# A change to a kernel

A Trainium2 kernel in raw Bass. Each change is traced through the code before it is run; then its result is given, and at the end why.

## The inputs

The reference program's inputs, by name, type and shape:

~~~text
x: float32 [32, 128, 128]
ctx_1024: float32 [32, 128, 128]
L0_xattn_Wq: float32 [128, 128]
L0_xattn_bq: float32 [128]
L0_xattn_Wk: float32 [128, 128]
L0_xattn_bk: float32 [128]
L0_xattn_Wv: float32 [128, 128]
L0_xattn_bv: float32 [128]
L0_xattn_Wo: float32 [128, 128]
L0_xattn_bo: float32 [128]
L0_ffn_gate_w: float32 [8, 128]
L0_ffn_gate_b: float32 [8]
L0_ffn_up_w: float32 [8, 408, 128]
L0_ffn_up_b: float32 [8, 408]
L0_ffn_gp_w: float32 [8, 408, 128]
L0_ffn_gp_b: float32 [8, 408]
L0_ffn_down_w: float32 [8, 128, 408]
L0_ffn_down_b: float32 [8, 128]
L1_xattn_Wq: float32 [128, 128]
L1_xattn_bq: float32 [128]
L1_xattn_Wk: float32 [128, 128]
L1_xattn_bk: float32 [128]
L1_xattn_Wv: float32 [128, 128]
L1_xattn_bv: float32 [128]
L1_xattn_Wo: float32 [128, 128]
L1_xattn_bo: float32 [128]
L1_ffn_wg: float32 [8, 128]
L1_ffn_w1: float32 [8, 256, 128]
L1_ffn_w3: float32 [8, 256, 128]
L1_ffn_w2: float32 [8, 128, 256]
~~~

## The kernel

This version passes the check below. Parts that the changes do not touch are left out, as marked.

~~~python
from contextlib import ExitStack
import concourse.bass as bass
from concourse import mybir
F32 = mybir.dt.float32
# ... lines 5 to 10 stand in the diff
HEADS = 16
HD = D // HEADS
QUADS = 4
GROUPS = HEADS // QUADS
SLOT = 32
ONES = 3 * HD
EXPERTS = 8
EPS = 1e-5
def need(engine, semaphore, count):
    if not isinstance(count, int) or count > 0:
        engine.wait_ge(semaphore, count)
# ... lines 22 to 45 stand in the diff
                        sp.dma_start(X[:], t["x"].rearrange("b p d -> p b d")).then_inc(loaded, 16)
                        sp.wait_ge(loaded, 16)
                    @block.gpsimd
                    def _(pool):
                        nc.gpsimd.memset(QB[:].bitcast(F32), 0.0)
# ... lines 51 to 59 stand in the diff
                half = inner.enter_context(nc.sbuf_tensor(f"half_{tag}", [P, 3, B], F32))
                stats_done = inner.enter_context(nc.semaphore(f"stats_done_{tag}"))
                aggr_done = inner.enter_context(nc.semaphore(f"aggr_done_{tag}"))
                eps_done = inner.enter_context(nc.semaphore(f"eps_done_{tag}"))
                with nc.Block() as block:
                    @block.vector
                    def _(dve):
                        with dve.Fori(0, B) as b:
                            nc.vector.bn_stats(stats[:, b, :], X[:, b, :]).then_inc(stats_done, 1)
                        dve.wait_ge(stats_done, B)
                        V = nc.vector
# ... lines 71 to 82 left out
                    def _(pool):
                        pool.wait_ge(aggr_done, 6)
                        nc.gpsimd.tensor_scalar(rstd[:], rstd[:], 1.0, EPS, ALU.mult,
                                                ALU.add).then_inc(eps_done, 1)
                        pool.wait_ge(eps_done, 1)
                        nc.gpsimd.tensor_tensor(rstd[:], rstd[:], minus_half[:], ALU.pow)
        def attention(layer):
            tag = f"L{layer}"
            scale = (1.0 / D ** 0.5) if layer == 0 else HD ** -0.5
            with ExitStack() as inner:
                def isb(name, shape, dtype=F32):
                    return inner.enter_context(nc.sbuf_tensor(f"{name}_{tag}", shape, dtype))
                def sem(name):
                    return inner.enter_context(nc.semaphore(f"{name}_{tag}"))
# ... lines 97 to 107 left out
                XN = isb("XN", [P, 2, D])
# ... lines 109 to 118 left out
                NM = isb("NM", [P, 2, GROUPS, P])
                MX = isb("MX", [P, 2, HEADS])
                E = isb("E", [P, GROUPS, QUADS, P])
                OS = isb("OS", [P, 2, GROUPS, P])
# ... lines 123 to 125 left out
                bank_t, bank_q, bank_k, bank_o = banks[0], banks[1], banks[2], banks[7]
                bank_s, bank_st = banks[3:5], banks[5:7]
                params_in = sem("params_in")
# ... lines 129 to 132 left out
                xn_ready, xb_ready = sem("xn_ready"), sem("xb_ready")
                t_done, xct_ready = sem("t_done"), sem("xct_ready")
# ... lines 135 to 142 left out
                out_done, x_done = sem("out_done"), sem("x_done")
                N_PARAMS = 10
                def pipeline(engine, step):
                    for n in range(-2, 4):
                        step(n, n % 4)
                    with engine.Fori(0, (B - 8) // 4) as j:
                        for r in range(4):
                            step(4 * j + 4 + r, r)
                    for n in range(B - 4, B + 3):
                        step(n, n % 4)
                def exists(n, ahead):
                    return not isinstance(n, int) or 0 <= n + ahead < B
# ... lines 155 to 158 left out
                with nc.Block() as block:
# ... lines 160 to 172 left out
                        def step(n, r):
                            p, q = r % 2, 1 - r % 2
                            if exists(n, 1):
                                sp.wait_ge(k_ready, n + 2)
                                spread(KB, KS[:, (r + 1) % 4, :, :], q, kb_in)
                            if exists(n, -1):
                                sp.wait_ge(qa_ready, n)
                                spread(QB, QA[:, q, :, :], q, qb_in)
                            if exists(n, 2) and exists(n, 4):
                                sp.wait_ge(t_done, n + 3)
                                sp.dma_start(C[:, p, :], t["ctx"][n + 4]).then_inc(ctx_in[p], 16)
# ... lines 184 to 305 left out
                    def _(act):
# ... lines 307 to 313 left out
                        def step(n, r):
                            p, q = r % 2, 1 - r % 2
                            if exists(n, 1):
                                for bank, Z, b, done, ready, used in ((bank_k, ZK, bk, k_done, zk_ready, k_ready),
# ... lines 318 to 320 left out
                                    for g in range(GROUPS):
                                        ins = nc.scalar.activation(Z[:, q, g, :], bank[:, P * g:P * g + P], ACT.Identity,
                                                                   bias=b[:, g:g + 1])
# ... lines 324 to 345 left out
                    def _(dve):
# ... lines 347 to 352 left out
                        def step(n, r):
# ... lines 354 to 396 left out
                            if mid:
# ... lines 398 to 401 left out
                                nc.vector.tensor_scalar(high.bitcast(F32R), maxima, -1.0, None, ALU.mult).then_inc(nh_ready, 1)
                                dve.wait_ge(nh_ready, n + 1)
                                nc.vector.scalar_tensor_tensor(NM[:, p, :, ONES + 1:P:SLOT].bitcast(F32R), maxima, -1.0,
                                                               high, ALU.mult, ALU.subtract).then_inc(nm_ready, 1)
                            if exists(n, -3):
                                dve.wait_ge(out_done, n - 2)
                                dve.wait_ge(xb_ready, n - 2)
                                nc.vector.tensor_tensor(X[:, n - 3, :], bank_t[:, 0:P], XB[:, q, :],
                                                        ALU.add).then_inc(x_done, 1)
                        pipeline(dve, step)
# ... lines 412 to 424 stand in the diff
                T2 = isb("T2", [P, B, EXPERTS])
                T3 = isb("T3", [P, B, EXPERTS])
                R1 = isb("R1", [P, B])
# ... lines 428 to 438 stand in the diff
                    with engine.Fori(0, (NCH - 2) // 2) as j:
                        for u in range(2):
                            chunk(2 * j + 2 + u, u)
                with nc.Block() as block:
                    @block.sync
# ... lines 444 to 453 stand in the diff
                        def chunk(c, u):
                            pe.wait_ge(xn_ready, 4 * c + 4)
                            need(pe, xt_ready, c - 1)
                            for k in range(4):
                                mm = nc.tensor.transpose(bank_t[u][:, P * k:P * k + P], XN[:, u, k, :], ident[:])
                            mm.then_inc(t_done, 1)
                        chunks(pe, chunk)
                        pe.wait_ge(xt_ready, NCH)
                        for b in range(B):
# ... lines 463 to 468 stand in the diff
                            act.wait_ge(t_done, c + 1)
                            nc.scalar.activation(XT[:, bass.ds(4 * c, 4), :], bank_t[u][:].rearrange("p (k c) -> p k c", k=4),
                                                 ACT.Copy).then_inc(xt_ready, 1)
# ... lines 472 to 497 stand in the diff
                            then(V.tensor_tensor(T1[:], logits, gate_b[:].unsqueeze(1).to_broadcast([P, B, EXPERTS]), ALU.add))
                        else:
                            then(V.tensor_copy(T1[:], logits))
                        then(V.tensor_reduce(R1[:], T1[:], AX_X, ALU.max))
                        V.tensor_tensor(LG[:], T1[:], wide(R1), ALU.subtract).then_inc(exp_in, 1)
# ... lines 503 to 510 left out
                        then(V.scalar_tensor_tensor(T2[:], T3[:], 1.0, T2[:], ALU.is_equal, ALU.mult))
                        then(V.scalar_tensor_tensor(PR[:], T2[:], -2.0, T1[:], ALU.mult, ALU.add))
                        then(V.tensor_reduce(V2[:], PR[:], AX_X, ALU.max))
                        then(V.tensor_tensor(LG[:], PR[:], wide(V2), ALU.is_equal))
# ... lines 515 to 668 stand in the diff
                with nc.Block() as block:
                    @block.sync
                    def _(sp):
                        sp.dma_start(t["out"].rearrange("b p d -> p b d"), X[:]).then_inc(stored, 16)
                        sp.wait_ge(stored, 16)
        load_constants()
        for layer in range(2):
            layer_norm_stats(f"A{layer}")
            attention(layer)
# ... lines 678 to 683 stand in the diff
    a = {k: np.asarray(v) for k, v in inputs.items()}
    out = {"x": a["x"], "ctx": a["ctx_1024"]}
    def heads_out(w):
        v = np.zeros((D, GROUPS, QUADS, SLOT), w.dtype)
        for part in range(3):
# ... lines 689 to 692 left out
        for part in range(3):
# ... lines 694 to 712 left out
    out["L0_gateT"] = a["L0_ffn_gate_w"].T
    out["L1_gateT"] = a["L1_ffn_wg"].T
    out["L0_gateB"] = np.broadcast_to(a["L0_ffn_gate_b"], (P, EXPERTS))
# ... lines 716 to 723 stand in the diff
            full[:F] = dT
# ... lines 725 to 732 stand in the diff
    import concourse.bacc as _bacc
    from concourse import mybir as _mybir
    from concourse.bass_utils import run_bass_kernel_spmd as _run
# ... lines 736 to 740 left out
    shape = inputs["x"].shape
# ... lines 742 to 745 left out
~~~

## The check

Each version is built for the chip and then run in the instruction-level simulator with its race detector on. The run must end, and the outputs must be finite and agree with the reference within bounds. A version can fail by a data race, a semaphore race, a deadlock, NaN or inf, wrong values, a read of memory that it has not written, or a refusal by the build. The simulator fills memory that was never written with NaN and refuses most reads of bytes that still belong to an earlier tile. The race detector takes semaphore waits and drains, with what follows from them, as order. Queue order serves between TensorE's matmuls and transposes, except in the row-tile case below; on another engine it does not order a compute instruction's write after an earlier compute instruction's read, whatever the distance. It also counts as data races, when nothing orders them, two engines on one PSUM bank and 32-partition quadrant, reads included; two matmuls from different row tiles of one tiling mode into one bank and quadrant; and two Pool instructions in which different Q7 cores both read or both write the same 16 partitions, the cores being counted from each operand's start partition. A wait on an engine's compute instruction covers its earlier compute instructions. Most reads of SBUF or PSUM bytes last written under another tensor's name are refused, padding included.

## Change 1, to the kernel above

~~~diff
--- before.py
+++ after.py
@@ -5,6 +5,8 @@
 F32R = mybir.dt.float32r
 ALU = mybir.AluOpType
 ACT = mybir.ActivationFunctionType
+BF16 = mybir.dt.bfloat16
+I32 = mybir.dt.int32
 AX_X = mybir.AxisListType.X
 P = 128
 D = 128
@@ -22,24 +24,36 @@
 def build_program(nc, t):
     B = t["x"].shape[0]
     NCH = B // 4
-    CH = 4 * P
+    TOKENS = B * P
+    SUBTILES = 2 * B + EXPERTS
+    TRASH = 2 * TOKENS
+    ROUND = float(2 ** 23)
     with ExitStack() as ctx:
         def sb(name, shape):
             return ctx.enter_context(nc.sbuf_tensor(name, shape, F32))
         banks = [ctx.enter_context(nc.psum_tensor(f"bank{i}", [P, 512], F32)) for i in range(8)]
         X = sb("X", [P, B, D])
-        XT = sb("XT", [D, B, P])
-        comb = sb("comb", [P, B, EXPERTS])
+        weight = sb("weight", [P, 2, B])
         ident = sb("ident", [P, P])
         mean = sb("mean", [P, B])
         rstd = sb("rstd", [P, B])
         minus_half = sb("minus_half", [P, B])
+        earlier = sb("earlier", [P, P])
+        ones = sb("ones", [P, P])
+        count = sb("count", [P, P])
+        count_p = sb("count_p", [P, 1])
+        index = ctx.enter_context(nc.sbuf_tensor("index", [P, 2, SUBTILES], I32))
+        expert_of = ctx.enter_context(nc.sbuf_tensor("expert_of", [P, SUBTILES], I32))
+        xn_rows = nc.dram_tensor("xn_rows", [TOKENS, D], F32, kind="Internal").ap()
+        results = nc.dram_tensor("results", [TRASH + P, D], F32, kind="Internal").ap()
         QB = ctx.enter_context(nc.sbuf_tensor("QB", [P, 2, GROUPS, QUADS, P], F32R))
         KB = ctx.enter_context(nc.sbuf_tensor("KB", [P, 2, GROUPS, QUADS, P], F32R))
         def load_constants():
             with ExitStack() as sems:
                 loaded = sems.enter_context(nc.semaphore("loaded_const"))
                 zeroed = sems.enter_context(nc.semaphore("ident_zeroed"))
+                count_i = sems.enter_context(nc.sbuf_tensor("count_i", [P, P], I32))
+                count_pi = sems.enter_context(nc.sbuf_tensor("count_pi", [P, 1], I32))
                 with nc.Block() as block:
                     @block.sync
                     def _(sp):
@@ -51,9 +65,16 @@
                         nc.gpsimd.memset(KB[:].bitcast(F32), 0.0)
                         nc.gpsimd.memset(minus_half[:], -0.5)
                         nc.gpsimd.memset(ident[:], 0.0).then_inc(zeroed, 1)
-                        pool.wait_ge(zeroed, 1)
+                        nc.gpsimd.memset(ones[:], 1.0).then_inc(zeroed, 1)
+                        nc.gpsimd.iota(count_i[:], [[1, P]], base=0, channel_multiplier=0).then_inc(zeroed, 1)
+                        nc.gpsimd.iota(count_pi[:], [[1, 1]], base=1, channel_multiplier=1).then_inc(zeroed, 1)
+                        pool.wait_ge(zeroed, 4)
                         nc.gpsimd.affine_select(out=ident[:], in_=ident[:], compare_op=ALU.not_equal, fill=1.0,
                                                 base=0, pattern=[[-1, P]], channel_multiplier=1)
+                        nc.gpsimd.affine_select(out=earlier[:], in_=ones[:], compare_op=ALU.is_gt, fill=0.0,
+                                                base=0, pattern=[[1, P]], channel_multiplier=-1)
+                        nc.gpsimd.tensor_copy(count[:], count_i[:])
+                        nc.gpsimd.tensor_copy(count_p[:], count_pi[:])
         def layer_norm_stats(tag):
             with ExitStack() as inner:
                 stats = inner.enter_context(nc.sbuf_tensor(f"stats_{tag}", [P, B, 6], F32))
@@ -412,13 +433,14 @@
         def route(layer):
             tag = f"R{layer}"
             with ExitStack() as inner:
-                def isb(name, shape):
-                    return inner.enter_context(nc.sbuf_tensor(f"{name}_{tag}", shape, F32))
+                def isb(name, shape, dtype=F32):
+                    return inner.enter_context(nc.sbuf_tensor(f"{name}_{tag}", shape, dtype))
                 def sem(name):
                     return inner.enter_context(nc.semaphore(f"{name}_{tag}"))
                 gate = isb("gate", [D, EXPERTS])
                 gate_b = isb("gate_b", [P, EXPERTS])
                 XN = isb("XN", [P, 2, 4, D])
+                XT = isb("XT", [D, B, P])
                 LG = isb("LG", [P, B, EXPERTS])
                 PR = isb("PR", [P, B, EXPERTS])
                 T1 = isb("T1", [P, B, EXPERTS])
@@ -428,11 +450,32 @@
                 V1 = isb("V1", [P, B])
                 V2 = isb("V2", [P, B])
                 KEEP = isb("KEEP", [P, B, EXPERTS])
-                bank_t, bank_l = banks[0:2], banks[2]
+                KEEPB = isb("KEEPB", [P, EXPERTS, B])
+                TOT = isb("TOT", [P, EXPERTS, B])
+                BEFORE = isb("BEFORE", [P, EXPERTS, B])
+                OVER = isb("OVER", [P, EXPERTS, B])
+                EDGE = isb("EDGE", [P, B])
+                tiles_of = isb("tiles_of", [P, EXPERTS])
+                tiles_to = isb("tiles_to", [P, EXPERTS])
+                SLOT_OF = isb("SLOT_OF", [P, 2 * B])
+                HI = isb("HI", [P, 2 * B])
+                LO = isb("LO", [P, 2 * B])
+                AT_LO = isb("AT_LO", [P, 2 * B, P], BF16)
+                AT_HI = isb("AT_HI", [P, 2 * B, SUBTILES], BF16)
+                WHO = isb("WHO", [P, 2 * B, 2, SUBTILES], BF16)
+                IDS = isb("IDS", [P, 2, SUBTILES])
+                UNUSED = isb("UNUSED", [P, SUBTILES])
+                ROW = isb("ROW", [P, 2, SUBTILES])
+                PASTP = isb("PASTP", [P, 1])
+                PAST = isb("PAST", [P, SUBTILES, EXPERTS - 1])
+                bank_t, bank_l, bank_r, bank_n, bank_i = banks[0:2], banks[2], banks[3], banks[4], banks[5]
                 params_in = sem("params_in")
                 xn_ready, t_done, xt_ready = sem("xn_ready"), sem("t_done"), sem("xt_ready")
                 lg_done, chain, exp_in, exp_out = sem("lg_done"), sem("chain"), sem("exp_in"), sem("exp_out")
-                keep_ready = sem("keep_ready")
+                keep_ready, picked, counted, placed = sem("keep_ready"), sem("picked"), sem("counted"), sem("placed")
+                rows_out = [sem("rows_out0"), sem("rows_out1")]
+                lo_ready, hi_ready, who_ready, ids_done = (sem("lo_ready"), sem("hi_ready"),
+                                                                     sem("who_ready"), sem("ids_done"))
                 def chunks(engine, chunk):
                     for c in range(2):
                         chunk(c, c)
@@ -444,10 +487,24 @@
                     def _(sp):
                         sp.dma_start(gate[:], t[f"L{layer}_gateT"]).then_inc(params_in, 16)
                         sp.dma_start(gate_b[:], t["L0_gateB"]).then_inc(params_in, 16)
+                        rows = xn_rows.rearrange("(b p) d -> p b d", p=P)
+                        def chunk(c, u):
+                            sp.wait_ge(xn_ready, 4 * c + 4)
+                            sp.dma_start(rows[:, bass.ds(4 * c, 4), :], XN[:, u, :, :]).then_inc(rows_out[u], 16)
+                        chunks(sp, chunk)
+                        for u in range(2):
+                            sp.wait_ge(rows_out[u], 16 * NCH // 2)
                     @block.gpsimd
                     def _(pool):
                         nc.gpsimd.memset(KEEP[:, :, 1:EXPERTS], 1.0)
                         nc.gpsimd.memset(KEEP[:, :, 0:1], 0.0).then_inc(keep_ready, 1)
+                        nc.gpsimd.memset(KEEPB[:, :, 1:B], 1.0)
+                        nc.gpsimd.memset(KEEPB[:, :, 0:1], 0.0)
+                        nc.gpsimd.tensor_scalar(PASTP[:], count_p[:], 1.0, float(TRASH), ALU.mult, ALU.add)
+                        nc.gpsimd.tensor_scalar(EDGE[:], count[:, 0:B], float(P), None, ALU.mult).then_inc(keep_ready, 1)
+                        pool.wait_ge(hi_ready, 1)
+                        nc.gpsimd.tensor_tensor(WHO[:, :, 1, :], AT_HI[:],
+                                                count[:, 0:2 * B].unsqueeze(2).to_broadcast([P, 2 * B, SUBTILES]), ALU.mult).then_inc(who_ready, 1)
                     @block.tensor
                     def _(pe):
                         pe.wait_ge(params_in, 32)
@@ -463,6 +520,16 @@
                             mm = nc.tensor.matmul(bank_l[:, EXPERTS * b:EXPERTS * b + EXPERTS], XT[:, b, :], gate[:],
                                                   start=True, stop=True)
                         mm.then_inc(lg_done, 1)
+                        pe.wait_ge(picked, 1)
+                        chosen = T2[:].rearrange("p b e -> p (b e)")
+                        nc.tensor.matmul(bank_r[:, 0:B * EXPERTS], earlier[:], chosen, start=True, stop=True)
+                        nc.tensor.matmul(bank_n[:, 0:B * EXPERTS], ones[:], chosen, start=True, stop=True).then_inc(counted, 1)
+                        pe.wait_ge(lo_ready, 2)
+                        pe.wait_ge(who_ready, 2)
+                        for k in range(2 * B):
+                            mm = nc.tensor.matmul(bank_i[:, 0:2 * SUBTILES], AT_LO[:, k, :], WHO[:, k, :, :],
+                                                  start=(k == 0), stop=(k == 2 * B - 1))
+                        mm.then_inc(ids_done, 1)
                     @block.scalar
                     def _(act):
                         def chunk(c, u):
@@ -472,26 +539,30 @@
                         chunks(act, chunk)
                         act.wait_ge(exp_in, 1)
                         nc.scalar.activation(PR[:], LG[:], ACT.Exp).then_inc(exp_out, 1)
+                        act.wait_ge(hi_ready, 1)
+                        nc.scalar.activation(WHO[:, :, 0, :], AT_HI[:], ACT.Copy, scale=count_p[:]).then_inc(who_ready, 1)
                     @block.vector
                     def _(dve):
                         def chunk(c, u):
                             need(dve, t_done, c - 1)
+                            if not isinstance(c, int) or c >= 2:
+                                dve.wait_ge(rows_out[u], (c - u) * 8)
                             for k in range(4):
                                 nc.vector.tensor_scalar(XN[:, u, k, :], X[:, 4 * c + k, :],
                                                         mean[:, bass.ds(4 * c + k, 1)],
                                                         rstd[:, bass.ds(4 * c + k, 1)], ALU.subtract,
                                                         ALU.mult).then_inc(xn_ready, 1)
                         chunks(dve, chunk)
-                        count = [0]
+                        chained = [0]
                         def then(ins):
-                            count[0] += 1
+                            chained[0] += 1
                             ins.then_inc(chain, 1)
-                            dve.wait_ge(chain, count[0])
+                            dve.wait_ge(chain, chained[0])
                         V = nc.vector
                         def wide(a):
                             return a[:].unsqueeze(2).to_broadcast([P, B, EXPERTS])
                         dve.wait_ge(params_in, 32)
-                        dve.wait_ge(keep_ready, 1)
+                        dve.wait_ge(keep_ready, 2)
                         dve.wait_ge(lg_done, 1)
                         logits = bank_l[:, 0:B * EXPERTS].rearrange("p (b e) -> p b e", e=EXPERTS)
                         if layer == 0:
@@ -515,154 +586,260 @@
                         then(V.tensor_tensor_scan(T3[:].rearrange("p b e -> p (b e)"), KEEP[:].rearrange("p b e -> p (b e)"),
                                                   LG[:].rearrange("p b e -> p (b e)"), 0.0, ALU.mult, ALU.add))
                         then(V.scalar_tensor_tensor(LG[:], T3[:], 1.0, LG[:], ALU.is_equal, ALU.mult))
-                        then(V.tensor_tensor(T2[:], T2[:], LG[:], ALU.add))
-                        then(V.tensor_tensor(V1[:], V1[:], V2[:], ALU.add))
+                        then(V.tensor_copy(PR[:], T2[:]))
+                        V.tensor_tensor(T2[:], T2[:], LG[:], ALU.add).then_inc(picked, 1)
+                        then(V.tensor_tensor(R1[:], V1[:], V2[:], ALU.add))
                         if layer == 0:
-                            then(V.tensor_scalar(V1[:], V1[:], 1e-20, None, ALU.add))
-                        then(V.reciprocal(V2[:], V1[:]))
-                        then(V.tensor_tensor(T1[:], T1[:], T2[:], ALU.mult))
-                        then(V.tensor_tensor(comb[:], T1[:], wide(V2), ALU.mult))
+                            then(V.tensor_scalar(R1[:], R1[:], 1e-20, None, ALU.add))
+                        then(V.reciprocal(R1[:], R1[:]))
+                        then(V.tensor_tensor(weight[:, 0, :], V1[:], R1[:], ALU.mult))
+                        then(V.tensor_tensor(weight[:, 1, :], V2[:], R1[:], ALU.mult))
+                        def flat(a):
+                            return a[:].rearrange("p e b -> p (e b)")
+                        def by_expert(bank):
+                            return bank[:, 0:B * EXPERTS].rearrange("p (b e) -> p e b", e=EXPERTS)
+                        def over_batches(a):
+                            return a[:].unsqueeze(2).to_broadcast([P, EXPERTS, B])
+                        dve.wait_ge(counted, 1)
+                        then(V.tensor_copy(TOT[:], by_expert(bank_n)))
+                        then(V.tensor_tensor_scan(flat(BEFORE), flat(KEEPB), flat(TOT), 0.0, ALU.mult, ALU.add))
+                        then(V.tensor_tensor(OVER[:], BEFORE[:, :, B - 1:B].to_broadcast([P, EXPERTS, B]),
+                                             EDGE[:].unsqueeze(1).to_broadcast([P, EXPERTS, B]), ALU.is_gt))
+                        then(V.tensor_reduce(tiles_of[:], OVER[:], AX_X, ALU.add))
+                        then(V.tensor_tensor_scan(tiles_to[:], ones[:, 0:EXPERTS], tiles_of[:], 0.0, ALU.mult, ALU.add))
+                        then(V.tensor_tensor(BEFORE[:], BEFORE[:], TOT[:], ALU.subtract))
+                        then(V.tensor_tensor(tiles_of[:], tiles_to[:], tiles_of[:], ALU.subtract))
+                        then(V.scalar_tensor_tensor(BEFORE[:], over_batches(tiles_of), float(P), BEFORE[:], ALU.mult, ALU.add))
+                        then(V.tensor_tensor(BEFORE[:], BEFORE[:], by_expert(bank_r), ALU.add))
+                        slots = BEFORE[:].rearrange("p e b -> p b e")
+                        then(V.tensor_tensor(PR[:], PR[:], slots, ALU.mult))
+                        then(V.tensor_tensor(LG[:], LG[:], slots, ALU.mult))
+                        then(V.tensor_reduce(SLOT_OF[:, 0:B], PR[:], AX_X, ALU.add))
+                        then(V.tensor_reduce(SLOT_OF[:, B:2 * B], LG[:], AX_X, ALU.add))
+                        then(V.tensor_scalar(HI[:], SLOT_OF[:], 1.0 / P, -(P - 1) / (2.0 * P), ALU.mult, ALU.add))
+                        then(V.tensor_scalar(HI[:], HI[:], ROUND, None, ALU.add))
+                        then(V.tensor_scalar(HI[:], HI[:], ROUND, None, ALU.subtract))
+                        V.scalar_tensor_tensor(LO[:], HI[:], -float(P), SLOT_OF[:], ALU.mult, ALU.add).then_inc(placed, 1)
+                        V.tensor_tensor(AT_HI[:], count[:, 0:SUBTILES].unsqueeze(1).to_broadcast([P, 2 * B, SUBTILES]),
+                                        HI[:].unsqueeze(2).to_broadcast([P, 2 * B, SUBTILES]), ALU.is_equal).then_inc(hi_ready, 1)
+                        dve.wait_ge(placed, 1)
+                        for c in range(2):
+                            half = slice(B * c, B * c + B)
+                            V.tensor_tensor(AT_LO[:, half, :], count[:].unsqueeze(1).to_broadcast([P, B, P]),
+                                            LO[:, half].unsqueeze(2).to_broadcast([P, B, P]), ALU.is_equal).then_inc(lo_ready, 1)
+                        then(V.tensor_tensor(PAST[:], count[:, 0:SUBTILES].unsqueeze(2).to_broadcast([P, SUBTILES, EXPERTS - 1]),
+                                             tiles_to[:, 0:EXPERTS - 1].unsqueeze(1).to_broadcast([P, SUBTILES, EXPERTS - 1]),
+                                             ALU.is_ge))
+                        then(V.tensor_reduce(UNUSED[:], PAST[:], AX_X, ALU.add))
+                        then(V.tensor_copy(expert_of[:], UNUSED[:]))
+                        dve.wait_ge(ids_done, 1)
+                        then(V.tensor_copy(IDS[:], bank_i[:, 0:2 * SUBTILES].rearrange("p (a k) -> p a k", a=2)))
+                        then(V.tensor_scalar(UNUSED[:], IDS[:, 0, :], 0.5, None, ALU.is_lt))
+                        then(V.tensor_scalar(UNUSED[:], UNUSED[:], PASTP[:], -1.0, ALU.mult, ALU.add))
+                        then(V.scalar_tensor_tensor(IDS[:, 0, :], IDS[:, 1, :], float(P), IDS[:, 0, :], ALU.mult, ALU.add))
+                        then(V.tensor_tensor(ROW[:, 1, :], IDS[:, 0, :], UNUSED[:], ALU.add))
+                        then(V.tensor_scalar(ROW[:, 0, :], ROW[:, 1, :], float(TOKENS), -float(TOKENS), ALU.is_ge, ALU.mult))
+                        then(V.tensor_scalar(UNUSED[:], ROW[:, 1, :], float(TRASH), -float(TOKENS), ALU.is_ge, ALU.mult))
+                        then(V.tensor_tensor(ROW[:, 0, :], ROW[:, 0, :], ROW[:, 1, :], ALU.add))
+                        then(V.tensor_tensor(ROW[:, 0, :], ROW[:, 0, :], UNUSED[:], ALU.add))
+                        then(V.tensor_copy(index[:], ROW[:]))
         def experts(layer):
             tag = f"F{layer}"
             tiles, F = (4, 102) if layer == 0 else (2, 128)
+            W = tiles * F
             KD = F + 1 if layer == 0 else F
             with ExitStack() as inner:
-                def isb(name, shape):
-                    return inner.enter_context(nc.sbuf_tensor(f"{name}_{tag}", shape, F32))
+                def isb(name, shape, dtype=F32):
+                    return inner.enter_context(nc.sbuf_tensor(f"{name}_{tag}", shape, dtype))
                 def sem(name):
                     return inner.enter_context(nc.semaphore(f"{name}_{tag}"))
-                gw = isb("gw", [D, EXPERTS, tiles, F])
-                uw = isb("uw", [D, EXPERTS, tiles, F])
+                w_low = isb("w_low", [D, 2, EXPERTS, W], F32R)
+                w_high = isb("w_high", [D, 2, EXPERTS, W], F32R)
                 dw = isb("dw", [KD, EXPERTS, tiles, D])
-                gb = isb("gb", [F, EXPERTS * tiles])
-                ub = isb("ub", [F, EXPERTS * tiles])
-                GS = isb("GS", [P, 2, CH])
-                HP = isb("HP", [P, 2, CH])
-                H = isb("H", [P, 2, tiles, CH])
+                XG = isb("XG", [P, 4, D])
+                XH = isb("XH", [D, 2, P], F32R)
+                XL = isb("XL", [D, 2, P], F32R)
+                GS = isb("GS", [P, 2, W])
+                US = isb("US", [P, 2, W])
+                H = isb("H", [P, 2, W])
+                HT = isb("HT", [P, 2, tiles, P])
+                Y = isb("Y", [P, 4, D])
+                if layer == 0:
+                    bias = isb("bias", [P, 2, EXPERTS, W])
+                    HP = isb("HP", [P, 2, W])
                 params_in, ones_done = sem("params_in"), sem("ones_done")
-                g_done, u_done, gs_ready, hp_ready, h_ready = (sem("g_done"), sem("u_done"), sem("gs_ready"),
-                                                               sem("hp_ready"), sem("h_ready"))
+                high_ready, low_ready = sem("high_ready"), sem("low_ready")
+                xg_in = [sem(f"xg_in{i}") for i in range(4)]
+                y_out = [sem(f"y_out{i}") for i in range(4)]
+                t_done, xh_ready, xl_ready = sem("t_done"), sem("xh_ready"), sem("xl_ready")
+                g_done, u_done, gs_ready, us_ready = sem("g_done"), sem("u_done"), sem("gs_ready"), sem("us_ready")
+                hp_ready, h_ready = sem("hp_ready"), sem("h_ready")
                 if layer == 1:
-                    h_ready = hp_ready
-                y_done, x_done = sem("y_done"), sem("x_done")
-                bank_g, bank_u, bank_y = banks[0:2], banks[2:4], banks[4:6]
-                NT = EXPERTS * tiles
-                n_params = 5 if layer == 0 else 3
+                    h_ready = us_ready
+                ht_done, ht_ready, y_done, y_ready = sem("ht_done"), sem("ht_ready"), sem("y_done"), sem("y_ready")
+                bank_t, bank_ht = banks[0], banks[1]
+                bank_g, bank_u, bank_y = banks[2:4], banks[4:6], banks[6:8]
+                N_PARAMS = 4 if layer == 0 else 3
+                S = SUBTILES
+                def pipeline(engine, step):
+                    for n in range(-1, 8):
+                        step(n, n % 4)
+                    with engine.Fori(0, (S - 12) // 4) as j:
+                        for r in range(4):
+                            step(4 * j + 8 + r, r)
+                    for n in range(S - 4, S + 2):
+                        step(n, n % 4)
+                def exists(n, ahead):
+                    return not isinstance(n, int) or 0 <= n + ahead < S
+                def ring(n, r):
+                    return (n - r) * 4 + 16
                 with nc.Block() as block:
                     @block.sync
                     def _(sp):
-                        sp.dma_start(gw[:], t[f"L{layer}_gpT"]).then_inc(params_in, 16)
-                        sp.dma_start(uw[:], t[f"L{layer}_upT"]).then_inc(params_in, 16)
+                        for i, name in enumerate(("gpT", "upT")):
+                            sp.dma_start(w_low[:, i, :, :].bitcast(F32), t[f"L{layer}_{name}"]).then_inc(params_in, 16)
                         sp.dma_start(dw[:], t[f"L{layer}_downT"]).then_inc(params_in, 16)
                         if layer == 0:
-                            sp.dma_start(gb[:], t["L0_gpB"]).then_inc(params_in, 16)
-                            sp.dma_start(ub[:], t["L0_upB"]).then_inc(params_in, 16)
+                            sp.dma_start(bias[:], t["L0_biasB"]).then_inc(params_in, 16)
                     @block.gpsimd
                     def _(pool):
-                        nc.gpsimd.memset(H[:], 1.0).then_inc(ones_done, 1)
+                        nc.gpsimd.memset(HT[:], 1.0).then_inc(ones_done, 1)
+                        def gather(n):
+                            need(pool, t_done, n - 3)
+                            pool.indirect_dma_start(XG[:, n % 4, :], None, xn_rows,
+                                                    bass.IndirectOffsetOnAxis(index[:, 0, n:n + 1], 0)).then_inc(xg_in[n % 4], 16)
+                        def scatter(n):
+                            pool.wait_ge(y_ready, n + 1)
+                            pool.indirect_dma_start(results, bass.IndirectOffsetOnAxis(index[:, 1, n:n + 1], 0),
+                                                    Y[:, n % 4, :], None).then_inc(y_out[n % 4], 16)
+                        for n in range(S + 3):
+                            if n < S:
+                                gather(n)
+                            if n >= 3 + 3:
+                                scatter(n - 6)
+                        for n in range(S - 3, S):
+                            scatter(n)
+                        for i in range(4):
+                            pool.wait_ge(y_out[i], 16 * S // 4)
                     @block.tensor
                     def _(pe):
-                        pe.wait_ge(params_in, 16 * n_params)
+                        pe.wait_ge(high_ready, 1)
+                        pe.wait_ge(low_ready, 1)
                         pe.wait_ge(ones_done, 1)
-                        def down(c, e, base):
-                            pe.wait_ge(h_ready, base * NT + tiles * (e + 1))
-                            if e >= 2:
-                                pe.wait_ge(x_done, base * EXPERTS + e - 1)
-                            elif not isinstance(base, int) or base:
-                                pe.wait_ge(x_done, base * EXPERTS + e - 1)
-                            for k in range(4):
+                        def step(n, r):
+                            u, v = r % 2, 1 - r % 2
+                            if exists(n, 1):
+                                pe.wait_ge(xg_in[(r + 1) % 4], ring(n + 1, (r + 1) % 4))
+                                need(pe, xl_ready, n + 1)
+                                nc.tensor.transpose(bank_t[:, 0:P], XG[:, (r + 1) % 4, :], ident[:]).then_inc(t_done, 1)
+                            if exists(n, 0):
+                                e = pe.value_load(expert_of[0:1, bass.ds(n, 1)], min_val=0, max_val=EXPERTS - 1)
+                                pe.wait_ge(xl_ready, n + 1)
+                                for i, (bank, free, done) in enumerate(((bank_g[u], gs_ready, g_done),
+                                                                        (bank_u[u], us_ready, u_done))):
+                                    need(pe, free, n - 1)
+                                    for k, (x, w) in enumerate(((XH, w_high), (XL, w_high), (XH, w_low))):
+                                        mm = nc.tensor.matmul(bank[:, 0:W], x[:, u, :], w[:, i, e, :], start=(k == 0), stop=(k == 2))
+                                    mm.then_inc(done, 1)
+                            if exists(n, -2):
+                                e = pe.value_load(expert_of[0:1, bass.ds(n - 2, 1)], min_val=0, max_val=EXPERTS - 1)
+                                pe.wait_ge(ht_ready, n - 1)
+                                need(pe, y_ready, n - 3)
                                 for j in range(tiles):
                                     K = KD if j == 0 else F
-                                    mm = nc.tensor.matmul(bank_y[e % 2][:, P * k:P * k + P],
-                                                          H[0:K, e % 2, j, P * k:P * k + P], dw[0:K, e, j, :],
+                                    mm = nc.tensor.matmul(bank_y[u][:, 0:D], HT[0:K, u, j, :], dw[0:K, e, j, :],
                                                           start=(j == 0), stop=(j == tiles - 1))
-                            mm.then_inc(y_done, 1)
-                        def chunk(c, base):
-                            xs = XT[:, bass.ds(4 * c, 4), :]
-                            for e in range(EXPERTS):
+                                mm.then_inc(y_done, 1)
+                            if exists(n, -1):
+                                pe.wait_ge(h_ready, n)
                                 for j in range(tiles):
-                                    m = e * tiles + j
-                                    first = isinstance(base, int) and base == 0
-                                    if m >= 2 or not first:
-                                        pe.wait_ge(gs_ready, base * NT + m - 1)
-                                    nc.tensor.matmul(bank_g[m % 2][0:F, :], gw[:, e, j, :], xs,
-                                                     start=True, stop=True).then_inc(g_done, 1)
-                                    if m >= 2 or not first:
-                                        pe.wait_ge(hp_ready, base * NT + m - 1)
-                                    nc.tensor.matmul(bank_u[m % 2][0:F, :], uw[:, e, j, :], xs,
-                                                     start=True, stop=True).then_inc(u_done, 1)
-                                if e >= 1:
-                                    down(c, e - 1, base)
-                            down(c, EXPERTS - 1, base)
-                        chunk(0, 0)
-                        with pe.Fori(1, NCH) as c:
-                            chunk(c, c)
+                                    mm = nc.tensor.transpose(bank_ht[0:F, P * j:P * j + P], H[:, v, F * j:F * j + F], ident[:])
+                                mm.then_inc(ht_done, 1)
+                        pipeline(pe, step)
                     @block.scalar
                     def _(act):
-                        if layer == 0:
-                            act.wait_ge(params_in, 16 * n_params)
+                        act.wait_ge(params_in, 16 * N_PARAMS)
                         act.wait_ge(ones_done, 1)
-                        def chunk(c, base):
-                            first = isinstance(base, int) and base == 0
-                            for m in range(NT + 1):
-                                if m < NT:
-                                    act.wait_ge(g_done, base * NT + m + 1)
-                                    if m >= 2 or not first:
-                                        act.wait_ge(hp_ready, base * NT + m - 1)
-                                    if layer == 0:
-                                        nc.scalar.activation(GS[0:F, m % 2, :], bank_g[m % 2][0:F, :], ACT.Identity,
-                                                             bias=gb[:, m:m + 1]).then_inc(gs_ready, 1)
-                                    else:
-                                        nc.scalar.activation(GS[0:F, m % 2, :], bank_g[m % 2][0:F, :],
-                                                             ACT.Silu).then_inc(gs_ready, 1)
-                                if layer == 0 and m >= 1:
-                                    k = m - 1
-                                    e, j = k // tiles, k % tiles
-                                    act.wait_ge(hp_ready, base * NT + k + 1)
-                                    if j == 0 and (e >= 2 or not first):
-                                        act.wait_ge(y_done, base * EXPERTS + e - 1)
-                                    nc.scalar.activation(H[0:F, e % 2, j, :], HP[0:F, k % 2, :],
-                                                         ACT.Silu).then_inc(h_ready, 1)
-                        chunk(0, 0)
-                        with act.Fori(1, NCH) as c:
-                            chunk(c, c)
+                        nc.scalar.activation(w_high[:], w_low[:].bitcast(F32), ACT.Copy).then_inc(high_ready, 1)
+                        def step(n, r):
+                            u, v = r % 2, 1 - r % 2
+                            if exists(n, 1):
+                                act.wait_ge(t_done, n + 2)
+                                need(act, u_done, n)
+                                nc.scalar.activation(XH[:, v, :], bank_t[:, 0:P], ACT.Copy).then_inc(xh_ready, 1)
+                            if layer == 1 and exists(n, 0):
+                                act.wait_ge(g_done, n + 1)
+                                need(act, us_ready, n - 1)
+                                nc.scalar.activation(GS[:, u, :], bank_g[u][:, 0:W], ACT.Silu).then_inc(gs_ready, 1)
+                            if exists(n, -2):
+                                act.wait_ge(y_done, n - 1)
+                                if exists(n, -6):
+                                    act.wait_ge(y_out[(r + 2) % 4], ring(n - 6, (r + 2) % 4))
+                                nc.scalar.activation(Y[:, (r + 2) % 4, :], bank_y[u][:, 0:D], ACT.Copy).then_inc(y_ready, 1)
+                            if exists(n, -1):
+                                act.wait_ge(ht_done, n)
+                                need(act, y_done, n - 2)
+                                nc.scalar.activation(HT[0:F, v, :, :], bank_ht[0:F, 0:tiles * P].rearrange("p (j k) -> p j k", j=tiles),
+                                                     ACT.Copy).then_inc(ht_ready, 1)
+                            if layer == 0 and exists(n, 0):
+                                act.wait_ge(hp_ready, n + 1)
+                                need(act, ht_done, n - 1)
+                                nc.scalar.activation(H[:, u, :], HP[:, u, :], ACT.Silu).then_inc(h_ready, 1)
+                        pipeline(act, step)
                     @block.vector
                     def _(dve):
-                        if layer == 0:
-                            dve.wait_ge(params_in, 16 * n_params)
-                        dve.wait_ge(ones_done, 1)
-                        def update(c, e, base):
-                            dve.wait_ge(y_done, base * EXPERTS + e + 1)
-                            for k in range(4):
-                                if k == 0 and not (isinstance(base, int) and base == 0 and e == 0):
-                                    dve.wait_ge(x_done, base * EXPERTS + e)
-                                ins = nc.vector.scalar_tensor_tensor(
-                                    X[:, 4 * c + k, :], bank_y[e % 2][:, P * k:P * k + P],
-                                    comb[:, 4 * c + k, e:e + 1], X[:, 4 * c + k, :], ALU.mult, ALU.add)
-                            ins.then_inc(x_done, 1)
-                        def chunk(c, base):
-                            first = isinstance(base, int) and base == 0
-                            for m in range(NT):
-                                e, j = m // tiles, m % tiles
-                                dve.wait_ge(gs_ready, base * NT + m + 1)
-                                dve.wait_ge(u_done, base * NT + m + 1)
-                                if layer == 0:
-                                    if m >= 2 or not first:
-                                        dve.wait_ge(h_ready, base * NT + m - 1)
-                                    nc.vector.scalar_tensor_tensor(HP[0:F, m % 2, :], bank_u[m % 2][0:F, :],
-                                                                   ub[:, m:m + 1], GS[0:F, m % 2, :], ALU.add,
-                                                                   ALU.mult).then_inc(hp_ready, 1)
-                                else:
-                                    if j == 0 and (e >= 2 or not first):
-                                        dve.wait_ge(y_done, base * EXPERTS + e - 1)
-                                    nc.vector.tensor_tensor(H[0:F, e % 2, j, :], bank_u[m % 2][0:F, :],
-                                                            GS[0:F, m % 2, :], ALU.mult).then_inc(hp_ready, 1)
-                                if e >= 1 and j == tiles - 1:
-                                    update(c, e - 1, base)
-                            update(c, EXPERTS - 1, base)
-                        chunk(0, 0)
-                        with dve.Fori(1, NCH) as c:
-                            chunk(c, c)
+                        dve.wait_ge(high_ready, 1)
+                        nc.vector.tensor_tensor(w_low[:], w_low[:].bitcast(F32), w_high[:].bitcast(F32),
+                                                ALU.subtract).then_inc(low_ready, 1)
+                        def step(n, r):
+                            u, v = r % 2, 1 - r % 2
+                            if exists(n, 1):
+                                dve.wait_ge(xh_ready, n + 2)
+                                need(dve, u_done, n)
+                                nc.vector.tensor_tensor(XL[:, v, :], bank_t[:, 0:P], XH[:, v, :].bitcast(F32),
+                                                        ALU.subtract).then_inc(xl_ready, 1)
+                            if exists(n, 0) and layer == 0:
+                                e = dve.value_load(expert_of[0:1, bass.ds(n, 1)], min_val=0, max_val=EXPERTS - 1)
+                                dve.wait_ge(g_done, n + 1)
+                                need(dve, hp_ready, n - 1)
+                                nc.vector.tensor_tensor(GS[:, u, :], bank_g[u][:, 0:W], bias[:, 0, e, :], ALU.add).then_inc(gs_ready, 1)
+                                dve.wait_ge(u_done, n + 1)
+                                nc.vector.tensor_tensor(US[:, u, :], bank_u[u][:, 0:W], bias[:, 1, e, :], ALU.add).then_inc(us_ready, 1)
+                                dve.wait_ge(us_ready, n + 1)
+                                need(dve, h_ready, n - 1)
+                                nc.vector.tensor_tensor(HP[:, u, :], GS[:, u, :], US[:, u, :], ALU.mult).then_inc(hp_ready, 1)
+                            if exists(n, 0) and layer == 1:
+                                dve.wait_ge(u_done, n + 1)
+                                dve.wait_ge(gs_ready, n + 1)
+                                need(dve, ht_done, n - 1)
+                                nc.vector.tensor_tensor(H[:, u, :], bank_u[u][:, 0:W], GS[:, u, :], ALU.mult).then_inc(us_ready, 1)
+                        pipeline(dve, step)
+        def combine(layer):
+            QUARTER = B // 4
+            with ExitStack() as inner:
+                R = inner.enter_context(nc.sbuf_tensor(f"R_C{layer}", [P, 2, B, D], F32))
+                landed = [inner.enter_context(nc.semaphore(f"landed{i}_C{layer}")) for i in range(4)]
+                first_done = inner.enter_context(nc.semaphore(f"first_done_C{layer}"))
+                with nc.Block() as block:
+                    @block.sync
+                    def _(sp):
+                        rows = results[0:TRASH].rearrange("(c b p) d -> p c b d", c=2, p=P)
+                        for i in range(4):
+                            for c in range(2):
+                                part = slice(QUARTER * i, QUARTER * i + QUARTER)
+                                sp.dma_start(R[:, c, part, :], rows[:, c, part, :]).then_inc(landed[i], 16)
+                    @block.vector
+                    def _(dve):
+                        for i in range(4):
+                            dve.wait_ge(landed[i], 32)
+                            for c in range(2):
+                                if c == 1:
+                                    dve.wait_ge(first_done, QUARTER * (i + 1))
+                                with dve.Fori(QUARTER * i, QUARTER * i + QUARTER) as b:
+                                    ins = nc.vector.scalar_tensor_tensor(X[:, b, :], R[:, c, b, :], weight[:, c, bass.ds(b, 1)],
+                                                                         X[:, b, :], ALU.mult, ALU.add)
+                                    if c == 0:
+                                        ins.then_inc(first_done, 1)
         def store():
             with ExitStack() as sems:
                 stored = sems.enter_context(nc.semaphore("stored"))
@@ -678,6 +855,7 @@
             layer_norm_stats(f"F{layer}")
             route(layer)
             experts(layer)
+            combine(layer)
         store()
 def _layouts(inputs):
     import numpy as np
@@ -716,8 +894,8 @@
     for n, g, u, dn, tiles in ((0, "L0_ffn_gp_w", "L0_ffn_up_w", "L0_ffn_down_w", 4),
                                (1, "L1_ffn_w1", "L1_ffn_w3", "L1_ffn_w2", 2)):
         F = a[g].shape[1] // tiles
-        out[f"L{n}_gpT"] = a[g].transpose(2, 0, 1).reshape(D, EXPERTS, tiles, F)
-        out[f"L{n}_upT"] = a[u].transpose(2, 0, 1).reshape(D, EXPERTS, tiles, F)
+        out[f"L{n}_gpT"] = a[g].transpose(2, 0, 1)
+        out[f"L{n}_upT"] = a[u].transpose(2, 0, 1)
         dT = a[dn].transpose(2, 0, 1).reshape(tiles, F, EXPERTS, D).transpose(1, 2, 0, 3)
         if n == 0:
             full = np.zeros((F + 1, EXPERTS, tiles, D), dT.dtype)
@@ -725,8 +903,7 @@
             full[F, :, 0, :] = a["L0_ffn_down_b"]
             dT = full
         out[f"L{n}_downT"] = dT
-    out["L0_gpB"] = a["L0_ffn_gp_b"].reshape(EXPERTS * 4, 102).T
-    out["L0_upB"] = a["L0_ffn_up_b"].reshape(EXPERTS * 4, 102).T
+    out["L0_biasB"] = np.broadcast_to(np.stack([a["L0_ffn_gp_b"], a["L0_ffn_up_b"]]), (P, 2, EXPERTS, a["L0_ffn_gp_b"].shape[1]))
     return {k: np.ascontiguousarray(v) for k, v in out.items()}
 def kernel(**inputs):
     import numpy as _np
~~~

### Trace

1. Hunks in order.
 - Header: adds BF16 and I32.
 - Top level: drops CH, XT, comb; adds TOKENS, SUBTILES, TRASH, ROUND, weight, earlier, ones, count, count_p, index, expert_of, DRAM xn_rows and results.
 - load_constants: Pool memset, iotas, affine_selects, copies; zeroed reaches 4.
 - route declarations: new tiles, banks 3 to 5, semaphores rows_out, picked, counted, placed, lo/hi/who_ready, ids_done.
 - route bodies: SP stores XN rows; Pool and ACT build WHO; PE counts and places; DVE computes slots, index and expert_of.
 - experts: rewritten around gather, matmuls, scatter.
 - combine: new, reads results into R and adds into X.
 - layouts: gpT and upT flattened, biasB replaces two biases.

2. Constants. Does any consumer run before its producer? `pool.wait_ge(zeroed, 4)` covers ones, count_i and count_pi before the affine_selects and copies. Their writes are distinct tensors. `earlier` keeps 1 where column minus partition is positive, so as lhsT it sums tokens on lower partitions. count is 0..127 and count_p is 1..128. This closes.

3. Row stores in route. XN slot u is rewritten for chunk c. DVE waits `rows_out[u], (c - u) * 8`: c=2, u=0 gives 16; c=3, u=1 gives 16; c=4 gives 32. Each slot has one store in flight, and PE is covered by `need(dve, t_done, c - 1)`. The last wait `16 * NCH // 2` is the full count. Closed.

4. Ranking chain. `then(V.tensor_copy(PR[:], T2[:]))` saves the first choice before T2 gains LG. PE reads T2 after picked=1, and nothing writes T2 afterwards. bank_r and bank_n are separate banks, and counted sits on the later matmul, covering the earlier. DVE reads them only after counted. LG is multiplied by slots much later, behind chain waits that cover the picked instruction. Closed.

5. Offsets. TOT scanned with KEEPB (0 at b=0) gives inclusive counts per expert. OVER sums count > 128·b, the ceiling of the tile count. tiles_to is the inclusive scan; subtracting tiles_of gives the first tile. BEFORE then equals 128·first tile + earlier batches + earlier partitions. So the first token chosen for expert 0 has slot 0, the next slot 1, and so on.

6. Splitting the slot: does the rounding give floor(slot/128)? The lines are `HI = SLOT_OF * 1.0 / P - (P - 1) / (2.0 * P)`, then `HI[:], ROUND, None, ALU.add`, then the subtraction, with `ROUND = float(2 ** 23)`.
 - Slot 300: 2.34375 - 0.49609375 = 1.84765625. Above 2^23 the float32 spacing is 1, so the sum rounds to 2^23+2 and HI=2. Correct.
 - Slot 128: 0.50390625 rounds to 1. Correct.
 - Slot 127: 0.49609375 rounds to 0. Correct.
 - Slot 0: -0.49609375. The sum is 8388607.50390625, below 2^23, where spacing is 0.5. The neighbours are 8388607.5 and 8388608, and 8388607.5 is nearer. Subtracting gives HI = -0.5, not 0.
 - Slot 31: 0.2421875 - 0.49609375 = -0.25390625, still nearer -0.5. Slot 32: -0.24609375 goes to 0.
 So slots 0 to 31 get HI = -0.5. The Trainium skill gives VectorE's compute as FP32 internal, and HI is an F32 tile stored between the instructions, so nothing retains more precision.

7. Following HI = -0.5. `AT_HI` compares count (integers from 0) with HI, so its whole row for such a token is 0. LO = slot + 64, which still matches some AT_LO column, but both WHO halves for that k and partition are zero. bank_i receives nothing for the token. Positions 0 to 31 of subtile 0 keep IDS[:,0] = 0, because no other token owns them.

8. What then goes into index? `UNUSED = IDS < 0.5` is 1 there, so UNUSED = PASTP - 1 = TRASH + p, and ROW[:,1] = TRASH + p. The gather row becomes p, legal. The scatter sends those 32 results to the trash rows. The real rows k·128+p of the 32 missing assignments are in no index entry, so no scatter writes them.

9. Are those rows read? combine loads `rows = results[0:TRASH]` in full, all c and b, into R and multiplies by weight. In layer 0 nothing else writes results: it is Internal, and the scatters are its only writers. Never-written memory is NaN, so combine's load into R reads NaN for those rows. A nonzero expert 0 count suffices; with ordinary routing all 32 slots are occupied. Even a first occupied expert other than 0 would start at slot 0.

10. Gather ring. gather n waits t_done n-3, meaning tile n-4 was transposed. PE's ring value for tile 5 in slot 1 is 4·4+16=32, the second landing. ACT writes Y for tile m after y_out shows scatter m-4; at n=8, r=0 the wait is ring(2,2)=16. Closed. Tail: scatters reach S-4 in the loop, then S-3 to S-1, and 16·S//4 is each slot's count.

11. Trash rows: do scatters overlap? Empty slots in tiles n and n+1 can both write TRASH+p, and scatter n+1 waits only on `y_ready`, not scatter n's y_out. These two DRAM writes are unordered, and the Trainium skill says DMAs on one queue are not ordered. The wholly unused tail tiles would do so too. Nobody reads those rows. Whether the detector resolves indirect destinations is not printed, so this is a second, less certain fault.

12. Banks in experts. bank_t is rewritten after xl_ready n+1, which follows XH. bank_ht for tile n-1 follows the `ht_ready, n - 1` wait. bank_g and bank_u wait on gs_ready and us_ready n-1; bank_y waits y_ready n-3. The w_low overwrite waits high_ready. H in layer 1 waits ht_done; HP waits h_ready. All closed. W=408 and 4·128=512 fit one bank.

13. Weighing. The rounding fault is arithmetic, independent of schedule: 32 result rows stay unwritten in layer 0 and combine reads them. The trash-row overlap is a possible race, dependent on the detector's view of indirect writes. A refusal of the unwritten DRAM read, or finite wrong values if DRAM were zeroed, are lesser variants. The forecast is NaN arising in combine of layer 0.

Verdict before the run: it produces NaN or inf (chance of passing: 4 in 100).

### Result

The version failed with a data race.

~~~text
RaceCondition: Single-core race (core 0)
WRITE(results) without proper synchronization with prior op WRITE(results) that updates y_out0_F0 to 288, but this WRITE only waited on y_out0_F0 >= 272. Both are SDMA packets (numbered per (queue, engine) ring, over the whole run, in the order their producers registered them): prior is packet #140 on SWDGE queue 0 (qPoolDynamic) engine 0; current is packet #141 on SWDGE queue 0 (qPoolDynamic) engine 0: same ring (engine 0), but no packet from #140 up to (not including) #141 carries DMB or WB, and a bit on the later packet itself orders nothing before it. Remedy: DMB or WB on the earlier packe [cut]
Prior Instruction I-3585 :  PL DMACopy out=[dt.float32@results_set:[[128, 8320], [1, 128]]] in=[dt.float32@Y_F0_set:[[512, 128], [1, 128]], dt.int32@index_set+140:[[144, 128], [1, 1]], R[Pool_last_index_3583]] queue=qPoolDynamic mode=Copy oob_is_err=True cce_op=AluOpType.bypass single_packet=False ant_dge_precooked=False  update:S[y_out0_F0]+=16
Current Instruction I-3589 :  PL DMACopy out=[dt.float32@results_set:[[128, 8320], [1, 128]]] in=[dt.float32@Y_F0_set+128:[[512, 128], [1, 128]], dt.int32@index_set+141:[[144, 128], [1, 1]], R[Pool_last_index_3587]] queue=qPoolDynamic mode=Copy oob_is_err=True cce_op=AluOpType.bypass single_packet=False ant_dge_precooked=False  update:S[y_out1_F0]+=16
~~~

## Why change 1 failed

Another version passed the same check. Against the failing version (the hunks that bear on the fault; 2 others are left out):

~~~diff
--- before.py
+++ after.py
@@ -27,7 +27,7 @@
     TOKENS = B * P
     SUBTILES = 2 * B + EXPERTS
     TRASH = 2 * TOKENS
-    ROUND = float(2 ** 23)
+    ROUND = float(3 * 2 ** 22)
     with ExitStack() as ctx:
         def sb(name, shape):
             return ctx.enter_context(nc.sbuf_tensor(name, shape, F32))
@@ -45,7 +45,7 @@
         index = ctx.enter_context(nc.sbuf_tensor("index", [P, 2, SUBTILES], I32))
         expert_of = ctx.enter_context(nc.sbuf_tensor("expert_of", [P, SUBTILES], I32))
         xn_rows = nc.dram_tensor("xn_rows", [TOKENS, D], F32, kind="Internal").ap()
-        results = nc.dram_tensor("results", [TRASH + P, D], F32, kind="Internal").ap()
+        results = nc.dram_tensor("results", [TRASH + SUBTILES * P, D], F32, kind="Internal").ap()
         QB = ctx.enter_context(nc.sbuf_tensor("QB", [P, 2, GROUPS, QUADS, P], F32R))
         KB = ctx.enter_context(nc.sbuf_tensor("KB", [P, 2, GROUPS, QUADS, P], F32R))
         def load_constants():
@@ -466,7 +466,7 @@
                 IDS = isb("IDS", [P, 2, SUBTILES])
                 UNUSED = isb("UNUSED", [P, SUBTILES])
                 ROW = isb("ROW", [P, 2, SUBTILES])
-                PASTP = isb("PASTP", [P, 1])
+                PASTEND = isb("PASTEND", [P, SUBTILES])
                 PAST = isb("PAST", [P, SUBTILES, EXPERTS - 1])
                 bank_t, bank_l, bank_r, bank_n, bank_i = banks[0:2], banks[2], banks[3], banks[4], banks[5]
                 params_in = sem("params_in")
@@ -474,6 +474,7 @@
                 lg_done, chain, exp_in, exp_out = sem("lg_done"), sem("chain"), sem("exp_in"), sem("exp_out")
                 keep_ready, picked, counted, placed = sem("keep_ready"), sem("picked"), sem("counted"), sem("placed")
                 rows_out = [sem("rows_out0"), sem("rows_out1")]
+                past_part = sem("past_part")
                 lo_ready, hi_ready, who_ready, ids_done = (sem("lo_ready"), sem("hi_ready"),
                                                                      sem("who_ready"), sem("ids_done"))
                 def chunks(engine, chunk):
@@ -500,7 +501,10 @@
                         nc.gpsimd.memset(KEEP[:, :, 0:1], 0.0).then_inc(keep_ready, 1)
                         nc.gpsimd.memset(KEEPB[:, :, 1:B], 1.0)
                         nc.gpsimd.memset(KEEPB[:, :, 0:1], 0.0)
-                        nc.gpsimd.tensor_scalar(PASTP[:], count_p[:], 1.0, float(TRASH), ALU.mult, ALU.add)
+                        nc.gpsimd.tensor_scalar(PASTEND[:], count[:, 0:SUBTILES], float(P), float(TRASH), ALU.mult,
+                                                ALU.add).then_inc(past_part, 1)
+                        pool.wait_ge(past_part, 1)
+                        nc.gpsimd.tensor_tensor(PASTEND[:], PASTEND[:], count_p[:].to_broadcast([P, SUBTILES]), ALU.add)
                         nc.gpsimd.tensor_scalar(EDGE[:], count[:, 0:B], float(P), None, ALU.mult).then_inc(keep_ready, 1)
                         pool.wait_ge(hi_ready, 1)
                         nc.gpsimd.tensor_tensor(WHO[:, :, 1, :], AT_HI[:],
@@ -635,12 +639,12 @@
                         dve.wait_ge(ids_done, 1)
                         then(V.tensor_copy(IDS[:], bank_i[:, 0:2 * SUBTILES].rearrange("p (a k) -> p a k", a=2)))
                         then(V.tensor_scalar(UNUSED[:], IDS[:, 0, :], 0.5, None, ALU.is_lt))
-                        then(V.tensor_scalar(UNUSED[:], UNUSED[:], PASTP[:], -1.0, ALU.mult, ALU.add))
                         then(V.scalar_tensor_tensor(IDS[:, 0, :], IDS[:, 1, :], float(P), IDS[:, 0, :], ALU.mult, ALU.add))
-                        then(V.tensor_tensor(ROW[:, 1, :], IDS[:, 0, :], UNUSED[:], ALU.add))
-                        then(V.tensor_scalar(ROW[:, 0, :], ROW[:, 1, :], float(TOKENS), -float(TOKENS), ALU.is_ge, ALU.mult))
-                        then(V.tensor_scalar(UNUSED[:], ROW[:, 1, :], float(TRASH), -float(TOKENS), ALU.is_ge, ALU.mult))
-                        then(V.tensor_tensor(ROW[:, 0, :], ROW[:, 0, :], ROW[:, 1, :], ALU.add))
+                        then(V.tensor_tensor(ROW[:, 1, :], UNUSED[:], PASTEND[:], ALU.mult))
+                        then(V.scalar_tensor_tensor(ROW[:, 1, :], IDS[:, 0, :], 1.0, ROW[:, 1, :], ALU.subtract, ALU.add))
+                        then(V.tensor_scalar(ROW[:, 0, :], IDS[:, 0, :], TOKENS + 0.5, -float(TOKENS), ALU.is_ge, ALU.mult))
+                        then(V.tensor_tensor(ROW[:, 0, :], ROW[:, 0, :], IDS[:, 0, :], ALU.add))
+                        then(V.tensor_scalar(UNUSED[:], UNUSED[:], count_p[:], -1.0, ALU.mult, ALU.add))
                         then(V.tensor_tensor(ROW[:, 0, :], ROW[:, 0, :], UNUSED[:], ALU.add))
                         then(V.tensor_copy(index[:], ROW[:]))
         def experts(layer):
~~~

The message names two scatters into `results`. `index` has 72 columns per half, so `index_set+140` and `+141` are columns 68 and 69 of the destination half: tiles 68 and 69 of layer 0.

In the failing version `PASTP` is TRASH + p + 1, and `UNUSED*PASTP - 1` gives every unused position on partition p the same row, TRASH + p, whatever its tile. Adjacent tiles with unused positions on one partition therefore write one DRAM row. `scatter` waits only on `y_ready`. Through ACT, tile 68's Y waited for tile 64's scatter, the 17th in that ring: 272. Tile 68's own completion makes 288, and nothing before tile 69's scatter waits for it.

The rule is in the message (same ring, no barrier) and on the DMA page: two DMAs on one engine that write the same bytes are not ordered by that; a wait on the first one's completion semaphore orders them.

The repair gives `results` `TRASH + SUBTILES * P` rows. `PASTEND`, with its `past_part` wait, makes each unused destination TRASH + 128·k + p, unique per tile. That removes the overlap rather than hiding it.

On a chip this race alone harms nothing: combine reads only `results[0:TRASH]`, so the disputed rows are never read.

The trace in hindsight. Step 13 ranked wrongly. Step 11 had found the pair: "Empty slots in tiles n and n+1 can both write TRASH+p". It was set aside because "Whether the detector resolves indirect destinations is not printed". But 72 tiles hold 64 tiles' worth of assignments, so trailing tiles can be wholly unused, and the check counts unordered writes as races even if nobody reads the bytes. These scatters run in `experts(0)`, before `combine(0)` where step 9's NaN would arise, so the race is met first. The message names tiles 68 and 69 rather than 0 and 1, so the checker likely does use the actual indices.

The rounding fault of steps 6 to 9 recounts correctly: slots 0 to 31 give HI = -0.5. The run stopped before showing its effect (not run). The passing version lacks it: `ROUND = float(3 * 2 ** 22)` keeps the sum where float32 spacing is 1.

To carry over. When indirect DMAs send padding to shared dummy rows, check whether two scatters in flight can hit the same row, even a row nobody reads, and rank that against faults that appear only in a later block.
